# A change to a kernel

A Trainium2 kernel in raw Bass. Each change is traced through the code before it is run; then its result is given, and at the end why.

## The inputs

From the reference program:

~~~python
kernel_name = 'mk_gnn_resnorm_d4_gnn_r64_650d6b'
~~~

The reference program's inputs, by name, type and shape:

~~~text
x: float32 [100000, 48]
src: int32 [25000]
dst: int32 [25000]
edge_attr_40: float32 [25000, 40]
edge_type_8: int32 [25000]
edge_weight: float32 [25000]
edge_weight1: float32 [25000, 1]
node_type_119: int32 [100000]
node_vec: float32 [100000]
L0_gnn_W1: float32 [48, 40]
L0_gnn_b1: float32 [48]
L0_gnn_W2: float32 [48, 48]
L0_gnn_b2: float32 [48]
L0_gnn_emb: float32 [119, 32]
L0_gnn_adaptW: float32 [32, 32]
L0_gnn_gamma: float32 [48]
L0_gnn_beta: float32 [48]
L1_gnn_lap_coefs: float32 [11]
L1_gnn_mf_weights: float32 [1, 11, 1]
L2_gnn_W: float32 [48, 48]
L2_gnn_b: float32 [48]
L3_gnn_weight1: float32 [8, 48, 48]
L3_gnn_weight2: float32 [8, 48, 48]
L3_gnn_bias1: float32 [48]
L3_gnn_bias2: float32 [48]
~~~

## The kernel

This version passes the check below. Parts that the changes do not touch are left out, as marked.

~~~python
from contextlib import ExitStack
import numpy as np
import concourse.bass as bass
from concourse import mybir
from concourse.alu_op_type import AluOpType as ALU
ACT = mybir.ActivationFunctionType
AX = mybir.AxisListType
F32 = mybir.dt.float32
I32 = mybir.dt.int32
I16 = mybir.dt.int16
BF16 = mybir.dt.bfloat16
RMAX = bass.bass_isa.ReduceOp.max
P = 128
N = 100000
E = 25000
D = 48
# ... lines 17 to 21 left out
CUTOFF = 6.0
EPS = 1e-5
# ... lines 24 to 26 left out
NF = NP // P
# ... lines 28 to 39 left out
CH = 56
NC = NF // CH
PI = float(np.pi)
REFINED = 3
assert NP == P * NF and NF % (2 * CH) == 0 and SINK + GE <= NP
# ... lines 45 to 64 left out
def program(nc, a, out):
    with ExitStack() as ctx:
        def sb(name, shape, dt=F32):
            return ctx.enter_context(nc.sbuf_tensor(name, shape, dt))
# ... lines 69 to 77 left out
        agg0_t = table("agg0_t", NP, AW)
        pow_t = table("pow_t", 4 * NP, D)
        y_t = table("y_t", NP, D)
        agg2_t = table("agg2_t", NP, D)
        agg3_t = table("agg3_t", NP, D)
        x2_t = table("x2_t", NP, D)
        x3_t = table("x3_t", NP, D)
        edge_t = table("edge_t", EP + 1, 4)
        x1_t = pow_t[0:NP, :]
        ident = sb("ident", [P, P])
        iota_lo = sb("iota_lo", [P, LO], I16)
        earlier = sb("earlier", [P, 2, GE])
        zeros = sb("zeros", [P, FILL])
        bias3 = sb("bias3", [P, FILL])
        sink = sb("sink", [P, TB])
        src_i = sb("src_i", [P, T + TB], I32)
        dst_i = sb("dst_i", [P, T + TB], I32)
        src_f = sb("src_f", [P, T])
        dst_f = sb("dst_f", [P, T])
        kind_s = sb("kind_s", [P, T])
        srows = sb("srows", [P, T, 2])
        dist = sb("dist", [P, T])
        cutw = sb("cutw", [P, T])
        norm = sb("norm", [P, T])
        w1t = sb("w1t", [R, D])
        b1c = sb("b1c", [D, 1])
        w2b = sb("w2b", [D + 1, D])
        embt = sb("embt", [G, NEL])
        adwt = sb("adwt", [G, G])
        vmat = sb("vmat", [G, NEL])
        kindm = sb("kindm", [NEL, NEL])
# ... lines 109 to 114 stand in the diff
        wl2 = sb("wl2", [2 * D + 1, 2 * D])
        wr1 = sb("wr1", [D, NREL * D])
        br1 = sb("br1", [P, 3])
        wr2 = sb("wr2", [P, 3 * D])
        relc = sb("relc", [P, 3])
        b3b = sb("b3b", [P, D])
        s_ix = sem("indices_loaded")
        s_w = sem("weights_loaded")
        s_c = sem("constants_made")
        s_z = sem("zeros_made")
        s_agg0 = sem("agg0_cleared")
        s_pow = sem("power_tables_cleared")
        s_y = sem("filter_table_cleared")
        s_agg3 = sem("agg3_cleared")
        def piece(eng, tbl, tile, i, width, done):
            flat = tbl.rearrange("a b -> (a b)").rearrange("(p c) -> p c", p=P)
            eng.dma_start(flat[:, bass.ds(i * width, width)], tile[:, 0:width]).then_inc(done, 16)
        def pieces(tbl, width):
            assert tbl.shape[0] * tbl.shape[1] % (P * width) == 0 and width <= FILL
            return tbl.shape[0] * tbl.shape[1] // (P * width)
        WEIGHTS = [(w1t, "w1t"), (b1c, "b1"), (w2b, "w2b"), (embt, "embt"), (adwt, "adwt"),
                   (gammab, "gamma"), (betab, "beta"), (jac, "jacobi"), (coef[:, 0, :], "lap"),
                   (coef[:, 1, :], "mf"), (wl2, "wl2"), (wr1, "wr1"), (br1, "br1"),
                   (wr2, "wr2"), (relc, "relc"), (b3b, "b3"), (dist, "dist"), (norm, "norm")]
        BROADCAST = ("gamma", "beta", "jacobi", "lap", "mf", "b3")
        SR = 20
        with ExitStack() as ph, nc.Block() as block:
            def tmp(name, shape, dt=F32):
                return ph.enter_context(nc.sbuf_tensor(name, shape, dt))
            digit = tmp("digit", [P, 4, T], I32)
            digit_f = tmp("digit_f", [P, 4, T])
# ... lines 146 to 163 left out
            s_sq = sem("outdegree_root")
# ... lines 165 to 171 left out
            def _(sp):
# ... lines 173 to 182 left out
                for tbl, width, done in early:
                    for i in range(pieces(tbl, width)):
                        if k * T // total > 0:
                            sp.wait_ge(s_hot, k * T // total)
                        piece(sp, tbl, zeros, i, width, done)
# ... lines 188 to 191 left out
                sp.dma_start(indeg_t.rearrange("(h l) c -> h (l c)", h=HI), indeg[:, :]).then_inc(s_st, 16)
                sp.wait_ge(s_st, 32)
            @block.gpsimd
            def _(pool):
                pool.iota(iota_lo[:, :], pattern=[[1, LO]], base=0, channel_multiplier=0).then_inc(s_c, 1)
                pool.memset(ident[:, :], 0.0).then_inc(s_c, 1)
                pool.memset(earlier[:, :, :], 1.0).then_inc(s_c, 1)
                pool.iota(sink[:, :], pattern=[[0, TB // 2], [P, 2]], base=SINK, channel_multiplier=1,
                          allow_small_or_imprecise_dtypes=True).then_inc(s_c, 1)
                pool.wait_ge(s_c, 4)
                pool.affine_select(out=ident[:, :], in_=ident[:, :], compare_op=ALU.not_equal, fill=1.0,
                                   base=0, pattern=[[-1, P]], channel_multiplier=1).then_inc(s_c, 1)
                for u in range(2):
                    pool.affine_select(out=earlier[:, u, :], in_=earlier[:, u, :], compare_op=ALU.is_gt,
                                       fill=0.0, base=u * P, pattern=[[-1, GE]],
                                       channel_multiplier=1).then_inc(s_c, 1)
                with pool.Fori(0, T // (2 * SR)) as i:
                    for h in range(2):
                        pool.wait_ge(s_kst, i * 2 + h + 1)
                        pool.nop(nofuse=True)
                        for u in range(SR):
                            pool.indirect_dma_start(
                                out=ring[:, h, u:u + 1], out_offset=None, in_=a["kind"],
                                in_offset=bass.IndirectOffsetOnAxis(ap=stage[:, h, u:u + 1], axis=0),
                            ).then_inc(s_kg[h], 16)
            @block.vector
            def _(dve):
                n = [0]
                def link(ins):
                    n[0] += 1
# ... lines 222 to 227 stand in the diff
                    link(dve.tensor_scalar(digit[:, j, :], ids[:, 0:T], 10, None, ALU.logical_shift_right))
                    link(dve.tensor_scalar(digit[:, j + 1, :], ids[:, 0:T], LO - 1, None, ALU.bitwise_and))
                link(dve.tensor_copy(digit_f[:, :, :], digit[:, :, :]))
                link(dve.tensor_copy(src_f[:, :], src_i[:, 0:T]))
                link(dve.tensor_copy(dst_f[:, :], dst_i[:, 0:T]))
                dve.wait_ge(s_c, 7)
                dve.sem_inc(s_hotu, TB)
                with dve.Fori(0, NB) as i:
                    for u in range(TB):
                        for j in range(2):
                            if j == 0:
                                dve.wait_ge(s_hotu, i * TB + u + 1)
                            dve.tensor_scalar(hot_hi[:, u, j, :], iota_lo[:, 0:HI],
                                              digit_f[:, 2 * j, bass.ds(i * TB + u, 1)], None, ALU.is_equal)
                            ins = dve.tensor_scalar(hot_lo[:, u, j, :], iota_lo[:, :],
                                                    digit_f[:, 2 * j + 1, bass.ds(i * TB + u, 1)], None,
                                                    ALU.is_equal)
                        ins.then_inc(s_hot, 1)
                dve.wait_ge(s_w, 16 * len(WEIGHTS))
                link(dve.tensor_scalar(cutw[:, :], dist[:, :], CUTOFF, None, ALU.min))
                dve.sem_inc(s_cut, 1)
                dve.wait_ge(s_cut, 2)
                link(dve.tensor_scalar(cutw[:, :], cutw[:, :], 1.0, 0.5, ALU.add, ALU.mult))
                link(dve.tensor_scalar(dist[:, :], dist[:, :], CUTOFF, None, ALU.is_lt))
                link(dve.tensor_tensor(cutw[:, :], cutw[:, :], dist[:, :], ALU.mult))
                dve.wait_ge(s_m, 1)
                dve.tensor_copy(vmat[:, :], mat_p[0:G, 0:NEL]).then_inc(s_mc, 1)
                dve.wait_ge(s_m, 2)
                link(dve.tensor_copy(kindm[:, :], mat2_p[0:NEL, 0:NEL]))
                dve.wait_ge(s_coef, 1)
# ... lines 258 to 271 left out
                dve.sem_inc(s_sq, 1)
# ... lines 273 to 277 left out
                dve.wait_ge(s_sq, 2)
            @block.scalar
            def _(act):
# ... lines 281 to 297 left out
                act.activation(cutw[:, :], cutw[:, :], ACT.Sin, bias=halfpi[:, 0:1],
                               scale=-PI / CUTOFF).then_inc(s_cut, 1)
                act.activation(coef[:, 2, :], coef[:, 0, :], ACT.Tanh).then_inc(s_coef, 1)
                act.wait_ge(s_sq, 1)
                act.activation(srow[:, :, 1:2].rearrange("h l c -> h (l c)"), outdeg[:, :],
                               ACT.Sqrt).then_inc(s_sq, 1)
                act.wait_ge(s_sq, 2)
# ... lines 305 to 326 left out
        def later(i):
            return not isinstance(i, int) or i > 0
# ... lines 329 to 378 left out
        with ExitStack() as ph, nc.Block() as block:
# ... lines 380 to 444 left out
            def _(pool):
                pool.iota(iota_f[:, :], pattern=[[1, NEL]], base=0, channel_multiplier=0,
# ... lines 447 to 450 left out
            def _(act):
                def front(j):
# ... lines 453 to 455 left out
                    act.activation(hid[0:D, :], hid_p[0:D, :], ACT.Silu, bias=b1c[:, 0:1]).then_inc(s_hid, 1)
# ... lines 457 to 530 left out
            def _(dve):
# ... lines 532 to 544 left out
                def matrices(qj, s):
# ... lines 546 to 552 left out
                    for u in range(TB):
                        ins = dve.scalar_tensor_tensor(out=junk[:, u, :], in0=keys[:, s, u // 2, :],
                                                       scalar=src_f[:, bass.ds(j * TB + u, 1)],
                                                       in1=earlier[:, u % 2, :], op0=ALU.is_equal, op1=ALU.mult,
                                                       accum_out=rank[:, u:u + 1])
# ... lines 558 to 565 left out
                def step(q, s):
# ... lines 567 to 575 left out
                    for u in range(TB):
                        ins = dve.scalar_tensor_tensor(out=junk2[:, u, :], in0=iota_f[:, :],
                                                       scalar=kind_d[:, u:u + 1], in1=logit_p[:, s, u, 0:NEL],
                                                       op0=ALU.is_equal, op1=ALU.mult,
                                                       accum_out=logit[:, u:u + 1])
# ... lines 581 to 611 left out
        indeg_n = sb("indeg_n", [P, NF])
        cj_n = sb("cj_n", [P, NF])
        dinv_n = sb("dinv_n", [P, NF])
        none_n = sb("none_n", [P, NF])
        s_ld = [sem(f"nodes_loaded{s}") for s in range(2)]
        def loaded(dense, i):
            return i * 32 + (dense * (16 * NC) + 32)
        def nodes(tbl, c, width):
            return tbl.rearrange("(p f) d -> p (f d)", p=P)[:, bass.ds(c * (CH * width), CH * width)]
        def stream(sp, loads, stores, s_res, s_st):
            def load(c, s, tbl, width, tile):
                sp.dma_start(tile[:, s, :, :].rearrange("p f d -> p (f d)"),
                             nodes(tbl, c, width)).then_inc(s_ld[s], 16)
            def store(c, s):
                sp.wait_ge(s_res, c + 1)
                for tbl, width, tile in stores:
                    sp.dma_start(nodes(tbl, c, width),
                                 tile[:, s, :, :].rearrange("p f d -> p (f d)")).then_inc(s_st[s], 16)
            def step(q, s):
                c = q * 2 + s
                for tbl, width, tile, s_used, late in loads:
                    if late and not later(c) or isinstance(c, int) and c + 2 - late >= NC:
                        continue
                    sp.wait_ge(s_used, c + (1 - late))
                    load(c + (2 - late), (s + late) % 2, tbl, width, tile)
                if later(c):
                    store(c - 1, 1 - s)
            for c in range(2):
                for tbl, width, tile, _, _ in loads:
                    load(c, c, tbl, width, tile)
            chunks(sp, step)
            store(NC - 1, 1)
            for s in range(2):
                sp.wait_ge(s_st[s], 16 * len(stores) * (NC // 2))
        class Norm:
            s_cent = sem("norm_centred")
            s_sq = sem("norm_squared")
            s_var = sem("norm_variance")
            s_root = sem("norm_root")
            done = 0
            def __init__(self, x, sq, stat, per_chunk):
                self.x, self.sq, self.stat, self.per = x, sq, stat, per_chunk
                self.base = Norm.done
                Norm.done += per_chunk * NC
            def count(self, c, k):
                if self.per == 1:
                    return c + (self.base + 1)
                if k == 0:
                    return c * 2 + self.base if later(c) else self.base + 1
                return c * 2 + (self.base + (2 if isinstance(c, int) and c == NC - 1 else 3))
            def centre(self, dve, c, s, did, need, k):
                need(did(dve.tensor_reduce(self.stat[:, s, 0, :], self.x[:, s, :, :], AX.X, ALU.add)))
                need(did(dve.tensor_scalar(self.stat[:, s, 0, :], self.stat[:, s, 0, :], -1.0 / D, None,
                                           ALU.mult)))
                dve.tensor_tensor(self.x[:, s, :, :], self.x[:, s, :, :],
                                  self.stat[:, s, 0, :].unsqueeze(2).to_broadcast([P, CH, D]),
                                  ALU.add).then_inc(self.s_cent, 1)
            def variance(self, dve, c, s, did, need, k):
                dve.wait_ge(self.s_sq, self.count(c, k))
                need(did(dve.tensor_reduce(self.stat[:, s, 1, :], self.sq[:, s, :, :], AX.X, ALU.add)))
                dve.tensor_scalar(self.stat[:, s, 1, :], self.stat[:, s, 1, :], 1.0 / D, EPS, ALU.mult,
                                  ALU.add).then_inc(self.s_var, 1)
            def scale(self, dve, c, s, did, need, k, out):
                dve.wait_ge(self.s_root, self.count(c, k))
                need(did(dve.reciprocal(self.stat[:, s, 2, :], self.stat[:, s, 2, :])))
                return dve.tensor_tensor(out[:, s, :, :], self.x[:, s, :, :],
                                         self.stat[:, s, 2, :].unsqueeze(2).to_broadcast([P, CH, D]), ALU.mult)
# ... lines 679 to 684 stand in the diff
        def chunks(eng, step, n=None):
            step(0, 0)
            step(0, 1)
            first = n[0] if n else 0
            with eng.Fori(1, NC // 2 - 1) as q:
                if n:
                    n[1] = (q - 1) * n[2]
                step(q, 0)
                step(q, 1)
            if n:
                assert n[0] == first + n[2], n[0] - first
                n[:2] = [first, (NC // 2 - 2) * n[2]]
            step(NC // 2 - 1, 0)
            step(NC // 2 - 1, 1)
        def chain_of(dve, s_v, n):
            def did(ins):
                n[0] += 1
                ins.then_inc(s_v, 1)
                return n[0]
            def need(k):
                dve.wait_ge(s_v, n[1] + k)
            return did, need
        with ExitStack() as ph, nc.Block() as block:
            def tmp(name, shape, dt=F32):
                return ph.enter_context(nc.sbuf_tensor(name, shape, dt))
            xin = tmp("d0_x", [P, 2, CH, XW])
            agg = tmp("d0_agg", [P, 2, CH, AW])
            x = tmp("d0_sum", [P, 2, CH, D])
            sq = tmp("d0_sq", [P, 2, CH, D])
            stat = tmp("d0_stat", [P, 2, 3, CH])
            stage = tmp("sr_stage", [P, 2, SR], I32)
            ring = tmp("sr_ring", [P, 2, SR, 2])
            ln = Norm(x, sq, stat, 2)
            s_st = [sem(f"d0_stored{s}") for s in range(2)]
            s_used = sem("d0_features_used")
            s_aggu = sem("d0_sums_used")
            s_sc = sem("d0_scaled")
            s_aff = sem("d0_gamma_beta")
            s_res = sem("d0_result")
            s_v = sem("d0_chain")
            s_n = sem("node_degrees")
            s_nr = sem("node_roots")
            s_stage = sem("source_index_staged")
            s_got = [sem(f"source_rows_got{h}") for h in range(2)]
            s_kept = sem("source_rows_kept")
            @block.sync
            def _(sp):
                sp.dma_start(indeg_n[:, :], indeg_t.rearrange("(p f) c -> p (f c)", p=P)).then_inc(s_n, 16)
                stream(sp, [(agg0_t, AW, agg, s_aggu, 0), (xz_t.bitcast(F32), XW, xin, s_used, 1)],
                       [(x1_t, D, sq)], s_res, s_st)
            @block.gpsimd
            def _(pool):
                def keep(h, at):
                    pool.nop(nofuse=True)
                    pool.tensor_copy(srows[:, :, :].rearrange("p t c -> p (t c)")[:, at],
                                     ring[:, h, :, :].rearrange("p t c -> p (t c)")).then_inc(s_kept, 1)
                def gather(h, at):
                    pool.nop(nofuse=True)
                    pool.tensor_copy(stage[:, h, :], src_i[:, at]).then_inc(s_stage, 1)
                def fetch(h):
                    pool.nop(nofuse=True)
                    for u in range(SR):
                        pool.indirect_dma_start(
                            out=ring[:, h, u, :], out_offset=None, in_=srow_t,
                            in_offset=bass.IndirectOffsetOnAxis(ap=stage[:, h, u:u + 1], axis=0),
                        ).then_inc(s_got[h], 16)
# ... lines 751 to 766 left out
            def _(act):
                act.wait_ge(s_nr, 1)
                act.activation(cj_n[:, :], cj_n[:, :], ACT.Sqrt).then_inc(s_nr, 1)
                def step(q, s):
                    c = q * 2 + s
                    ln.square(act, c, s, 0)
                    if later(c):
                        ln.square(act, c - 1, 1 - s, 1)
                    ln.root(act, c, s, 0)
                    if later(c):
                        ln.root(act, c - 1, 1 - s, 1)
                    act.wait_ge(s_sc, c + 1)
                    for d in range(D):
                        ins = act.activation(x[:, s, :, d], x[:, s, :, d], ACT.Identity,
                                             bias=betab[:, d:d + 1], scale=gammab[:, d:d + 1])
                    ins.then_inc(s_aff, 1)
                chunks(act, step)
                ln.square(act, NC - 1, 1, 1)
                ln.root(act, NC - 1, 1, 1)
            @block.vector
            def _(dve):
                n = [0, 0, 2 * 13]
                did, need = chain_of(dve, s_v, n)
                def again(c, s):
# ... lines 791 to 793 left out
                    ln.centre(dve, c, s, did, need, 1)
                def finish(c, s):
                    ln.scale(dve, c, s, did, need, 1, sq).then_inc(s_res, 1)
                def step(q, s):
# ... lines 798 to 801 left out
                    need(did(dve.tensor_scalar(stat[:, s, 0, :], agg[:, s, :, D], 1e-8, None, ALU.max)))
                    need(did(dve.reciprocal(stat[:, s, 1, :], stat[:, s, 0, :])))
                    need(did(dve.tensor_tensor(x[:, s, :, :], agg[:, s, :, 0:D],
                                               stat[:, s, 1, :].unsqueeze(2).to_broadcast([P, CH, D]),
# ... lines 806 to 810 left out
                    ln.centre(dve, c, s, did, need, 0)
                    if later(c):
                        again(c - 1, 1 - s)
                    ln.variance(dve, c, s, did, need, 0)
                    if later(c):
                        ln.variance(dve, c - 1, 1 - s, did, need, 1)
                    ln.scale(dve, c, s, did, need, 0, x).then_inc(s_sc, 1)
# ... lines 818 to 827 left out
                again(NC - 1, 1)
                ln.variance(dve, NC - 1, 1, did, need, 1)
                finish(NC - 1, 1)
                dve.wait_ge(s_kept, T // SR)
        with ExitStack() as ph, nc.Block() as block:
# ... lines 833 to 853 left out
            count = tmp("count", [P, 1])
# ... lines 855 to 916 left out
            s_root = sem("p_first_weights")
            H2 = 2
            class Levels:
                def __init__(self, eng, tag):
                    self.eng = eng
                    self.reg = {x: eng.alloc_register(f"{tag}_{x}") for x in ("n", "c", "m", "b")}
                    eng.wait_ge(s_nx, 1)
                    for x, v in (("c", 0), ("b", 0)):
                        eng.reg_mov(self.reg[x], v)
                    self.first = self.sizes()
# ... lines 927 to 947 left out
            def _(pool):
                pool.iota(ebase[:, :], pattern=[[0, 1]], base=TOP - EP, channel_multiplier=T,
                          allow_small_or_imprecise_dtypes=True).then_inc(s_lv, 1)
                pool.iota(edge[:, :, 3:4].rearrange("p t c -> p (t c)"), pattern=[[1, T]], base=0,
# ... lines 952 to 967 left out
                def add(tbl, idx, rows, done, u):
                    pool.indirect_dma_start(
                        out=tbl, out_offset=bass.IndirectOffsetOnAxis(ap=idx[:, u:u + 1], axis=0),
                        in_=rows[:, u, :], in_offset=None, compute_op=ALU.add).then_inc(done, 16)
# ... lines 972 to 976 left out
                def power(k, refine):
# ... lines 978 to 984 left out
                    with pool.Fori(0, n) as i:
# ... lines 986 to 990 left out
                        for g in range(2):
# ... lines 992 to 994 left out
                            for tbl, idx, rows, done, ready, sent in (
# ... lines 996 to 1000 left out
                                pool.wait_ge(done, (c + i) * 64 + 32 * g)
                                pool.nop(nofuse=True)
                                for u in (2 * g, 2 * g + 1):
                                    add(tbl, idx, rows, done, u)
# ... lines 1005 to 1037 left out
            def _(act):
# ... lines 1039 to 1047 left out
                act.wait_ge(s_root, 1)
                act.activation(w_k[:, :], w_k[:, :], ACT.Sqrt).then_inc(s_root, 1)
                def power(k, refine):
# ... lines 1051 to 1056 left out
                    with act.Fori(0, n) as i:
# ... lines 1058 to 1069 left out
                        act.activation(rows_y[:, :, :], sum_p[:, :, 0:D], ACT.Copy,
                                       scale=qcur[:, 0:1]).then_inc(s_ry, 1)
# ... lines 1072 to 1091 left out
            def _(pe):
                pe.wait_ge(s_cnt, 1)
                pe.transpose(cnt_p[0:1, 0:P], count[:, 0:1], ident[:, :]).then_inc(s_cntt, 1)
                lv = Levels(pe, "pe")
                def power(k, refine):
# ... lines 1097 to 1109 left out
                    if refine:
                        pe.wait_ge(s_cnt, k + 2)
                        pe.nop(nofuse=True)
                        pe.transpose(cnt_p[0:1, 0:P], count[:, 0:1], ident[:, :]).then_inc(s_cntt, 1)
# ... lines 1114 to 1120 left out
            def _(dve):
# ... lines 1122 to 1132 left out
                def size_and_sort(k):
                    chain(dve.tensor_scalar(live[:, 0:T], key[:, :], 0.5, None, ALU.is_gt))
                    dve.tensor_reduce(count[:, :], live[:, 0:T], AX.X, ALU.add).then_inc(s_cnt, 1)
# ... lines 1136 to 1197 left out
                dve.reciprocal(w_k[:, :], lst[:, :, 2]).then_inc(s_root, 1)
                dve.wait_ge(s_root, 2)
                def power(k, refine):
# ... lines 1201 to 1211 left out
                    with dve.Fori(0, n) as i:
# ... lines 1213 to 1221 left out
                        for u in range(TB):
                            kg = keys[:, 2 * (u // 2):2 * (u // 2) + 2, :].rearrange("p a b -> p (a b)")
                            ins = dve.scalar_tensor_tensor(out=junk[:, u, :], in0=kg, scalar=dkey[:, u:u + 1],
                                                           in1=earlier[:, u % 2, :], op0=ALU.is_equal,
                                                           op1=ALU.mult, accum_out=rank[:, u:u + 1])
# ... lines 1227 to 1253 left out
                    if refine:
                        with dve.Fori(0, n) as i:
                            resume()
                            for h in range(2):
                                dve.wait_ge(s_fg[h], (c + i) * (16 * H2) + 16 * H2)
                                for u in range(H2):
                                    ins = dve.tensor_scalar(fjunk[:, h, u, :], fring[:, h, u, :], 0.0, 0.0,
                                                            ALU.is_equal, ALU.add, accum_out=fcount[:, h, u:u + 1])
                                chain(ins)
                                dve.sem_inc(s_ff, 1)
                                chain(dve.tensor_copy(zero_in[:, bass.ds(i * TB + h * H2, H2)], fcount[:, h, :]))
                            settle()
                        resume()
                        chain(dve.scalar_tensor_tensor(out=key[:, :], in0=zero_in[:, 0:T], scalar=D - 0.5,
                                                       in1=ttop[:, 0:T], op0=ALU.is_lt, op1=ALU.mult))
                        dve.nop(nofuse=True)
                        chain(dve.tensor_scalar(sizes_f[:, 2:3], sizes_f[:, 0:1],
                                                level[0:1, bass.ds(k + 2 * K, 1)], 1.0, ALU.mult, ALU.max))
                        size_and_sort(k + 1)
                        build(lv.sizes(), c + n)
                        chain(dve.reciprocal(w_k[:, :], lst[:, :, 2]))
                        settle()
                with dve.Fori(0, REFINED) as k:
                    power(k, True)
                with dve.Fori(REFINED, K) as k:
                    power(k, False)
        with ExitStack() as ph, nc.Block() as block:
            def tmp(name, shape, dt=F32):
                return ph.enter_context(nc.sbuf_tensor(name, shape, dt))
            xin = tmp("d1_x", [P, 2, CH, D])
            yin = tmp("d1_y", [P, 2, CH, D])
            x = tmp("d1_sum", [P, 2, CH, D])
            own = tmp("d1_own", [P, 2, CH, D])
            sq = tmp("d1_sq", [P, 2, CH, D])
            stat = tmp("d1_stat", [P, 2, 3, CH])
            ln = Norm(x, sq, stat, 1)
            s_st = [sem(f"d1_stored{s}") for s in range(2)]
            s_used = sem("d1_inputs_used")
            s_res = sem("d1_result")
            s_v = sem("d1_chain")
            @block.sync
            def _(sp):
                stream(sp, [(x1_t, D, xin, s_used, 0), (y_t, D, yin, s_used, 0)], [(x2_t, D, sq), (agg2_t, D, own)],
                       s_res, s_st)
            @block.scalar
# ... lines 1299 to 1312 stand in the diff
                    dve.tensor_tensor(
                        own[:, s, :, :], sq[:, s, :, :],
                        none_n[:, bass.ds((q * 2 + s) * CH, CH)].unsqueeze(2).to_broadcast([P, CH, D]),
                        ALU.mult).then_inc(s_res, 1)
                def step(q, s):
                    c = q * 2 + s
                    if later(q):
                        dve.wait_ge(s_res, c - 1)
                    dve.wait_ge(s_ld[s], loaded(1, q))
                    need(did(dve.tensor_tensor(
                        yin[:, s, :, :], yin[:, s, :, :],
                        dinv_n[:, bass.ds(c * CH, CH)].unsqueeze(2).to_broadcast([P, CH, D]), ALU.mult)))
                    need(did(dve.scalar_tensor_tensor(
                        out=x[:, s, :, :].rearrange("p f d -> p (f d)"),
# ... lines 1327 to 1341 stand in the diff
            def tmp(name, shape, dt=F32):
                return ph.enter_context(nc.sbuf_tensor(name, shape, dt))
            keys = tmp("e2_keys", [P, 2, TB // 2, GE], I32)
            same = tmp("e2_same", [P, 2, TB, GE])
            junk = tmp("e2_junk", [P, TB, GE])
            rank = tmp("e2_rank", [P, TB])
            sidx = tmp("e2_sidx", [P, 2, TB], I32)
            gidx = tmp("e2_gidx", [P, 2, TB], I32)
            xg = tmp("e2_xg", [P, 2, TB, D])
            msg = tmp("e2_msg", [P, TB, D])
            rows = tmp("e2_rows", [P, 2, TB, D])
            sum_p = ph.enter_context(nc.psum_tensor("e2_sum", [P, TB, 128], F32))
            s_key = [sem(f"e2_keys_loaded{s}") for s in range(2)]
            s_gx = [sem(f"e2_rows_got{s}") for s in range(2)]
            s_gi = sem("e2_gather_index")
            s_same = sem("e2_same")
            s_si = sem("e2_scatter_index")
            s_msg = sem("e2_messages")
            s_sum = sem("e2_sums")
            s_rows = sem("e2_rows_ready")
            s_add = [sem(f"e2_added{s}") for s in range(2)]
            s_v = sem("e2_chain")
            @block.sync
            def _(sp):
                sp.sem_inc(s_same, 1)
                def turn(q):
                    for s in range(2):
                        i = q * 2 + s
                        sp.wait_ge(s_same, i)
                        sp.dma_start(keys[:, s, :, :].rearrange("p a b -> p (a b)"),
                                     a["dst_rows"][bass.ds(i, 1), :].partition_broadcast(P)).then_inc(s_key[s], 16)
# ... lines 1373 to 1414 left out
            def _(dve):
# ... lines 1416 to 1421 left out
                def matrices(qj, s):
# ... lines 1423 to 1429 left out
                    for u in range(TB):
                        ins = dve.scalar_tensor_tensor(out=junk[:, u, :], in0=keys[:, s, u // 2, :],
                                                       scalar=dst_f[:, bass.ds(j * TB + u, 1)],
                                                       in1=earlier[:, u % 2, :], op0=ALU.is_equal, op1=ALU.mult,
                                                       accum_out=rank[:, u:u + 1])
# ... lines 1435 to 1451 left out
                            srows[:, bass.ds(i * TB + u, 1), 1:2].rearrange("p a b -> p (a b)"), None, ALU.mult)
                    chain(ins)
                    dve.sem_inc(s_msg, 1)
                    if exists(i + 1):
                        matrices(q + s, 1 - s)
                matrices(0, 0)
                step(0, 0)
                step(0, 1)
                first = n[0]
                with dve.Fori(1, NB // 2 - 2) as q:
                    n[:] = [first, (q - 1) * (2 * STEPS)]
                    step(q, 0)
                    step(q, 1)
                    assert n[0] == first + 2 * STEPS
                n[:] = [first, (NB // 2 - 3) * (2 * STEPS)]
                for i in range(NB - 4, NB):
                    step(i // 2, i % 2)
                for s in range(2):
                    dve.wait_ge(s_add[s], NB // 2 * 64)
        with ExitStack() as ph, nc.Block() as block:
            def tmp(name, shape, dt=F32):
                return ph.enter_context(nc.sbuf_tensor(name, shape, dt))
            def ptmp(name, shape, dt=F32):
                return ph.enter_context(nc.psum_tensor(name, shape, dt))
            NG = CH // 8
            xin = tmp("d2_x", [P, 2, CH, D])
            agg = tmp("d2_agg", [P, 2, CH, D])
            x = tmp("d2_sum", [P, 2, CH, D])
            sq = tmp("d2_sq", [P, 2, CH, D])
            stat = tmp("d2_stat", [P, 2, 3, CH])
            ht = tmp("d2_turned", [2 * D + 1, 2, 4 * P])
            ht_p = ptmp("d2_turned_p", [P, 512])
            hw_p = ptmp("d2_product", [P, NG, 512])
            ln = Norm(x, sq, stat, 1)
            s_st = [sem(f"d2_stored{s}") for s in range(2)]
            s_used = sem("d2_inputs_used")
            s_res = sem("d2_result")
            s_v = sem("d2_chain")
            s_h = sem("d2_h")
            s_ht = sem("d2_turned")
            s_hc = sem("d2_turned_copied")
            s_hw = sem("d2_product")
            s_hr = sem("d2_product_used")
            @block.sync
            def _(sp):
                stream(sp, [(x2_t, D, xin, s_used, 0), (agg2_t, D, agg, s_used, 0)], [(x3_t, D, sq)], s_res, s_st)
            @block.tensor
            def _(pe):
                def turn(c, s, g):
                    if g == 0:
                        pe.wait_ge(s_h, c + 2)
                    if g > 0 or later(c):
                        pe.wait_ge(s_hc, c * NG + g)
                    pe.nop(nofuse=True)
                    for j in range(4):
                        pair = agg[:, s, 8 * g + 2 * j:8 * g + 2 * j + 2, :].rearrange("p f d -> p (f d)")
                        ins = pe.transpose(ht_p[0:2 * D, j * P:(j + 1) * P], pair, ident[:, :])
                    ins.then_inc(s_ht, 1)
                def product(c, s, g):
                    pe.wait_ge(s_hc, c * NG + (g + 1))
                    if later(c):
                        pe.wait_ge(s_hr, c * NG + (g + 1 - NG))
                    pe.nop(nofuse=True)
                    for j in range(4):
                        ins = pe.matmul(hw_p[:, g, 2 * D * j:2 * D * (j + 1)], ht[:, (s + g) % 2, j * P:(j + 1) * P],
                                        wl2[:, :], start=True, stop=True)
                    ins.then_inc(s_hw, 1)
# ... lines 1519 to 1528 left out
            def _(act):
                def step(q, s):
                    c = q * 2 + s
                    for g in range(NG):
# ... lines 1533 to 1536 left out
                        if g == 4 and later(c):
                            ln.square(act, c - 1, 1 - s, 0)
                            ln.root(act, c - 1, 1 - s, 0)
                chunks(act, step)
                ln.square(act, NC - 1, 1, 0)
                ln.root(act, NC - 1, 1, 0)
            @block.vector
            def _(dve):
                n = [0, 0, 2 * 4]
                did, need = chain_of(dve, s_v, n)
                def scaled(q, s):
                    dve.wait_ge(s_ld[s], loaded(2, q))
                    dve.tensor_tensor(
                        agg[:, s, :, :], agg[:, s, :, :],
                        cj_n[:, bass.ds((q * 2 + s) * CH, CH)].unsqueeze(2).to_broadcast([P, CH, D]),
                        ALU.mult).then_inc(s_h, 1)
                def step(q, s):
                    c = q * 2 + s
                    if not isinstance(c, int) or c + 1 < NC:
# ... lines 1556 to 1571 left out
                    ln.centre(dve, c, s, did, need, 0)
                    ln.variance(dve, c, s, did, need, 0)
                    ln.scale(dve, c, s, did, need, 0, sq).then_inc(s_res, 1)
# ... lines 1575 to 1577 left out
        with ExitStack() as ph, nc.Block() as block:
# ... lines 1579 to 1635 left out
            def _(act):
# ... lines 1637 to 1642 left out
                def hidden(j):
                    for b in range(NJ):
                        act.wait_ge(s_hp, j * NJ + (b + 1))
                        act.wait_ge(s_hm, j + 1)
                        act.activation(hr[:, b, :], h_p[:, b, :], ACT.Relu, bias=br1[:, b:b + 1]).then_inc(s_hr, 1)
# ... lines 1648 to 1767 left out
                        masks(q + s, 1 - s)
                        index(q + s, 1 - s)
                    dve.wait_ge(s_sum, i + 2)
                    if later(q):
                        dve.wait_ge(s_add[s], q * 64)
                    dve.tensor_reduce(rows[:, s, :, :],
                                      sum_p[:, :, 0:3 * D].rearrange("p t (k d) -> p t d k", k=3), AX.X,
                                      ALU.add).then_inc(s_rows, 1)
                dve.sem_inc(s_msg, 1)
                dve.sem_inc(s_rows, 1)
                matrices(0, 0)
                masks(0, 0)
                index(0, 0)
                step(0, 0)
                step(0, 1)
                first = n[0]
                with dve.Fori(1, NB // 2 - 2) as q:
                    n[:] = [first, (q - 1) * (2 * STEPS)]
                    step(q, 0)
                    step(q, 1)
                    assert n[0] == first + 2 * STEPS
                n[:] = [first, (NB // 2 - 3) * (2 * STEPS)]
                for i in range(NB - 4, NB):
                    step(i // 2, i % 2)
                for s in range(2):
                    dve.wait_ge(s_add[s], NB // 2 * 64)
        with ExitStack() as ph, nc.Block() as block:
            def tmp(name, shape, dt=F32):
                return ph.enter_context(nc.sbuf_tensor(name, shape, dt))
            xin = tmp("d3_x", [P, 2, CH, D])
            agg = tmp("d3_agg", [P, 2, CH, D])
            x = tmp("d3_sum", [P, 2, CH, D])
            sq = tmp("d3_sq", [P, 2, CH, D])
            stat = tmp("d3_stat", [P, 2, 3, CH])
            ln = Norm(x, sq, stat, 1)
            s_st = [sem(f"d3_stored{s}") for s in range(2)]
            s_used = sem("d3_inputs_used")
            s_res = sem("d3_result")
            s_v = sem("d3_chain")
            @block.sync
            def _(sp):
                stream(sp, [(x3_t, D, xin, s_used, 0), (agg3_t, D, agg, s_used, 0)], [(out, D, sq)], s_res, s_st)
            @block.scalar
# ... lines 1811 to 1824 stand in the diff
                def step(q, s):
                    c = q * 2 + s
                    if later(q):
                        dve.wait_ge(s_res, c - 1)
                    dve.wait_ge(s_ld[s], loaded(3, q))
                    need(did(dve.scalar_tensor_tensor(
                        out=x[:, s, :, :].rearrange("p f d -> p (f d)"),
# ... lines 1832 to 1846 stand in the diff
def arrange(inputs):
    get = {k: np.asarray(v) for k, v in inputs.items()}
    f32, i32 = np.float32, np.int32
    xz = np.zeros((NP, XW), i32)
    xz[:N, 0:D] = get["x"].view(i32)
    xz[:N, D] = get["node_vec"].view(i32)
    xz[:N, D + 1] = get["node_type_119"]
    kind = np.zeros(NP, i32)
    kind[:N] = get["node_type_119"]
    def edges(v, fill=0):
        full = np.zeros((EP,) + v.shape[1:], v.dtype)
        full[:E] = v
        if len(v.shape) == 1 and fill:
            full[E:] = fill
        return full.reshape((P, T) + v.shape[1:])
    def columns(v):
        return np.concatenate([v, np.zeros((P, TB), v.dtype)], 1)
    def by_step(v):
        return np.ascontiguousarray(v.T).reshape(NB, TB * P)
    src = edges(get["src"].astype(i32), SPARE_SRC)
    dst = edges(get["dst"].astype(i32), SPARE_DST)
    ea = edges(get["edge_attr_40"])
    rel = edges(get["edge_type_8"].astype(i32))
    w2 = get["L2_gnn_W"]
    wl2 = np.zeros((2 * D + 1, 2 * D), f32)
    wl2[:D, :D] = w2.T
    wl2[D:2 * D, D:] = w2.T
    wl2[2 * D] = np.tile(get["L2_gnn_b"], 2)
    wr1, wr2, br1 = get["L3_gnn_weight1"], get["L3_gnn_weight2"], get["L3_gnn_bias1"]
    return {
        "xz": xz, "kind": kind[:, None],
# ... lines 1878 to 1907 left out
~~~

## The check

Each version is built for the chip and then run in the instruction-level simulator with its race detector on. The run must end, and the outputs must be finite and agree with the reference within bounds. A version can fail by a data race, a semaphore race, a deadlock, NaN or inf, wrong values, a read of memory that it has not written, or a refusal by the build. The simulator fills memory that was never written with NaN and refuses most reads of bytes that still belong to an earlier tile. The race detector takes semaphore waits and drains, with what follows from them, as order. Queue order serves between TensorE's matmuls and transposes, except in the row-tile case below; on another engine it does not order a compute instruction's write after an earlier compute instruction's read, whatever the distance. It also counts as data races, when nothing orders them, two engines on one PSUM bank and 32-partition quadrant, reads included; two matmuls from different row tiles of one tiling mode into one bank and quadrant; and two Pool instructions in which different Q7 cores both read or both write the same 16 partitions, the cores being counted from each operand's start partition. A wait on an engine's compute instruction covers its earlier compute instructions. Most reads of SBUF or PSUM bytes last written under another tensor's name are refused, padding included.

## Change 1, to the kernel above

~~~diff
--- before.py
+++ after.py
@@ -109,6 +109,7 @@
         gammab = sb("gammab", [P, D])
         betab = sb("betab", [P, D])
         halfpi = sb("halfpi", [P, 1])
+        eps = sb("eps", [P, 1])
         jac = sb("jac", [P, (K + 1) * (K + 1)])
         coef = sb("coef", [P, 6, K + 1])
         qk = sb("qk", [P, K + 2])
@@ -222,6 +223,7 @@
                     ins.then_inc(s_dig, 1)
                     dve.wait_ge(s_dig, n[0])
                 dve.memset(zeros[:, :], 0.0).then_inc(s_z, 1)
+                dve.memset(eps[:, :], EPS)
                 dve.memset(halfpi[:, :], PI / 2).then_inc(s_z, 1)
                 dve.wait_ge(s_ix, 32)
                 for j, ids in ((0, src_i), (2, dst_i)):
@@ -679,6 +681,15 @@
             def square(self, act, c, s, k):
                 act.wait_ge(self.s_cent, self.count(c, k))
                 act.activation(self.sq[:, s, :, :], self.x[:, s, :, :], ACT.Square).then_inc(self.s_sq, 1)
+            def square_sums(self, act, c, s, k):
+                act.wait_ge(self.s_cent, self.count(c, k))
+                for f in range(CH):
+                    ins = act.activation(self.sq[:, s, f, :], self.x[:, s, f, :], ACT.Square,
+                                         accum_out=self.stat[:, s, 1, f:f + 1])
+                ins.then_inc(self.s_sq, 1)
+                act.wait_ge(self.s_sq, self.count(c, k))
+                act.activation(self.stat[:, s, 2, :], self.stat[:, s, 1, :], ACT.Sqrt, bias=eps[:, 0:1],
+                               scale=1.0 / D).then_inc(self.s_root, 1)
             def root(self, act, c, s, k):
                 act.wait_ge(self.s_var, self.count(c, k))
                 act.activation(self.stat[:, s, 2, :], self.stat[:, s, 1, :], ACT.Sqrt).then_inc(self.s_root, 1)
@@ -1299,14 +1310,11 @@
             def _(act):
                 def step(q, s):
                     c = q * 2 + s
-                    if later(c):
-                        ln.root(act, c - 1, 1 - s, 0)
-                    ln.square(act, c, s, 0)
+                    ln.square_sums(act, c, s, 0)
                 chunks(act, step)
-                ln.root(act, NC - 1, 1, 0)
             @block.vector
             def _(dve):
-                n = [0, 0, 2 * 7]
+                n = [0, 0, 2 * 6]
                 did, need = chain_of(dve, s_v, n)
                 def finish(q, s):
                     need(did(ln.scale(dve, q * 2 + s, s, did, need, 0, sq)))
@@ -1327,15 +1335,12 @@
                         in0=xin[:, s, :, :].rearrange("p f d -> p (f d)"), scalar=qk[:, K + 1:K + 2],
                         in1=yin[:, s, :, :].rearrange("p f d -> p (f d)"), op0=ALU.mult, op1=ALU.add)))
                     dve.sem_inc(s_used, 1)
-                    if later(c):
-                        ln.variance(dve, c - 1, 1 - s, did, need, 0)
                     if later(q):
                         dve.wait_ge(s_st[s], q * 32)
                     ln.centre(dve, c, s, did, need, 0)
                     if later(c):
                         finish(q - 1 + s, 1 - s)
                 chunks(dve, step, n)
-                ln.variance(dve, NC - 1, 1, did, need, 0)
                 finish(NC // 2 - 1, 1)
         own_rows = sb("own_rows", [P, T], I32)
         with ExitStack() as ph, nc.Block() as block:
@@ -1811,14 +1816,11 @@
             def _(act):
                 def step(q, s):
                     c = q * 2 + s
-                    if later(c):
-                        ln.root(act, c - 1, 1 - s, 0)
-                    ln.square(act, c, s, 0)
+                    ln.square_sums(act, c, s, 0)
                 chunks(act, step)
-                ln.root(act, NC - 1, 1, 0)
             @block.vector
             def _(dve):
-                n = [0, 0, 2 * 5]
+                n = [0, 0, 2 * 4]
                 did, need = chain_of(dve, s_v, n)
                 def finish(c, s):
                     ln.scale(dve, c, s, did, need, 0, sq).then_inc(s_res, 1)
@@ -1832,15 +1834,12 @@
                         in0=agg[:, s, :, :].rearrange("p f d -> p (f d)"), scalar=0.0,
                         in1=xin[:, s, :, :].rearrange("p f d -> p (f d)"), op0=ALU.max, op1=ALU.add)))
                     dve.sem_inc(s_used, 1)
-                    if later(c):
-                        ln.variance(dve, c - 1, 1 - s, did, need, 0)
                     if later(q):
                         dve.wait_ge(s_st[s], q * 16)
                     ln.centre(dve, c, s, did, need, 0)
                     if later(c):
                         finish(c - 1, 1 - s)
                 chunks(dve, step, n)
-                ln.variance(dve, NC - 1, 1, did, need, 0)
                 finish(NC - 1, 1)
 def power_table(k):
     return 0 if k == 0 else 3 if k == 1 else 1 + k % 2
~~~

### Trace

**Step 1. The hunks in order.**
- Hunk 1 adds `eps`, an SBUF tensor `[P, 1]` F32.
- Hunk 2 adds `dve.memset(eps[:, :], EPS)` between the memsets of `zeros` and `halfpi`. It carries no increment.
- Hunk 3 adds `Norm.square_sums`. It makes CH = 56 Square activations with `accum_out` into `stat[:, s, 1, f]`, one `s_sq` increment, an ACT wait on `s_sq`, and a Sqrt into `stat[:, s, 2, :]` with one `s_root` increment.
- Hunk 4 (d1, ACT) replaces `ln.root` and `ln.square` by `square_sums` and drops the final `root`. In the same block, `n` goes from 2 * 7 to 2 * 6.
- Hunk 5 (d1, DVE) drops both `ln.variance` calls.
- Hunks 6 and 7 do the same for d3, with `n` going from 2 * 5 to 2 * 4.

**Step 2. `eps`.** Is the unsignalled memset visible to ACT before the first Sqrt in d1? ACT passes `act.wait_ge(self.s_cent, ...)` first. `s_cent` is incremented by a DVE compute instruction far later than the memset, and a wait on an engine's compute instruction covers that engine's earlier compute instructions. The bytes are written under the name `eps`, and nothing else writes them. `bias=eps[:, 0:1]` is a `[128,1]` pointer operand, which the Trainium skill's ScalarE page allows, along with an immediate scale and an accumulator output. The `s_z` total is unchanged, since the new memset has no increment. The tensor is four bytes per partition before padding, so space growth is small.

**Step 3. The order inside `square_sums`.** The 56 activations write distinct rows of `sq` and distinct columns of `stat[:, s, 1, :]`. The last carries `then_inc(self.s_sq, 1)`, and ACT then waits `count(c, k)`, which with `per == 1` is `c + base + 1`. Sqrt reads all 56 columns after that wait, and the wait covers the earlier 55. The formula is Sqrt(sum / D + EPS), the same value `variance` followed by `root` gave.

**Step 4. Reuse of the buffers in d1.** Take c = 2, s = 0.
- ACT writes `stat[:, 0, 1, f]` again, and the earlier reader is the Sqrt of c = 0 on ACT. Queue order does not order that write after that read. DVE's step 1 ends with `finish` for chunk 0, whose `scale` waits `s_root` at count(0). DVE's `centre(2)` then increments `s_cent`, on which ACT waits.
- `stat[:, 0, 2, :]` is read by the `scale` of chunk 0, which `need(did(...))` completes before `centre(2)`.
- `sq[:, 0]` is read by the stores of chunk 0. DVE's kept line `dve.wait_ge(s_st[s], q * 32)` stands before `centre(2)`.
- `x[:, 0]` is rewritten in step 2 after `finish` of chunk 0 has waited `s_root`, so ACT's reads of it are over.

The same chain holds for a middle chunk and for the last, whose `finish(NC // 2 - 1, 1)` waits on its Sqrt. No race appears in d1.

**Step 5. The DVE chain counts.** In d1 a full step makes these `did` calls: the multiply by `dinv_n`, the scalar_tensor_tensor, two in `centre`, the reciprocal, and the scale. That is 6, so 2 * 6 = 12 per loop trip, as the assertion in `chunks` requires. Step (0, 0) has 4 and step (0, 1) has 6, which makes `first` 10. In d3 a full step has one scalar_tensor_tensor, two in `centre` and one reciprocal, which is 4, so 2 * 4 agrees.

**Step 6. The class-wide semaphores.** `s_cent`, `s_sq`, `s_var` and `s_root` are made in the body of `class Norm`, so all four `ln` objects share them. Each object takes `self.base = Norm.done`, and then `Norm.done += per_chunk * NC`.

NF must be a multiple of 2 * CH = 112 with 128 * NF above N = 100000. The line that defines `NP` is left out; 784 is the smallest fit, giving NC = 14. The argument needs only the symbol NC. The bases are d0: 0, d1: 2NC, d2: 3NC, d3: 4NC, or 0, 28, 42 and 56 for NC = 14.

Does each block still raise every semaphore by its share?
- `s_cent`: `centre` is kept in every block, so yes.
- `s_sq`: once per chunk from `square_sums` in d1, so d1 supplies NC.
- `s_root`: once per chunk from the Sqrt in `square_sums`, so d1 supplies NC.
- `s_var`: the only increment printed is in `variance`, and both calls in d1 are gone. The replacement never touches `s_var`, so d1 supplies 0 where it supplied NC before.

**Step 7. Who waits on `s_var` afterwards?** d2 is not changed. Its ACT step still calls `ln.root(act, c - 1, 1 - s, 0)`, and `root` does `act.wait_ge(self.s_var, self.count(c, k))`. For chunk 0 of d2, count is 0 + 3NC + 1, which is 43 for NC = 14.

d0 runs `variance` twice per chunk, so it leaves 2NC = 28. d1 adds none. In d2, DVE's step 0 runs `ln.centre`, then `ln.variance`, which brings `s_var` to 29, then `ln.scale`, which waits `s_root` at count(0) = 43. `s_root` stands at 28 + 14 = 42 after d1.

The 43rd `s_root` increment comes from ACT's `root` for chunk 0, which waits for `s_var` 43 while it is 29. DVE cannot reach its next `variance` because it sits in `scale`. Even all NC variances of d2 would reach only 42.

**Step 8. Could an unseen line raise `s_var`?** The changed d1 bodies on ACT and DVE are printed, and d1's SP queue is the `stream` call alone. The left-out lines of d2 are unchanged. In the former version d1's NC variances made the count exact, so a surplus elsewhere would have let `root` pass before its own variance.

**Step 9. d3.** d3 waits on `s_sq`, `s_root` and `s_cent` only, all of which keep their full counts. Its `finish` ends with `s_res`, and the kept `dve.wait_ge(s_res, c - 1)` covers the reuse. Nothing else is found there, and the run would not get that far.

**Step 10. Weighing.** The d1 rewrite is ordered and its values are right. The fault lies in d2, which counts on d1's share of the shared `s_var`. ACT and DVE stop on each other at d2's first chunk on every schedule, and no race was found before that point. The forecast is a deadlock.

Verdict before the run: it deadlocks (chance of passing: 3 in 100).

### Result

The version deadlocked.

~~~text
DeadlockException: Deadlock detected!
simulate(): machine quiescent with 16 timeline(s) still parked — deadlock:
  core 0 I-6364: parked on SemWait { wait: SyncWait { sync_type: semaphore, id: 220, ant_name: Some("d2_inputs_used"), wait_mode: sem_ge_imm, wait_value: Some(2), wait_reg: None }, receive_overhead_ns: 0 }
  core 0 I-6593: parked on SemWait { wait: SyncWait { sync_type: semaphore, id: 225, ant_name: Some("d2_turned_copied"), wait_mode: sem_ge_imm, wait_value: Some(13), wait_reg: None }, receive_overhead_ns: 12 }
  core 0 I-7114: parked on SemWait { wait: SyncWait { sync_type: semaphore, id: 150, ant_name: Some("norm_variance"), wait_mode: sem_ge_imm, wait_value: Some(43), wait_reg: None }, receive_overhead_ns: 8 }
  core 0 I-7310: parked on SemWait { wait: SyncWait { sync_type: semaphore, id: 151, ant_name: Some("norm_root"), wait_mode: sem_ge_imm, wait_value: Some(43), wait_reg: None }, receive_overhead_ns: 7 }
[cut]
~~~

## Trying a fix

Steps 6 and 7 found it: ACT is parked on `norm_variance` 43 and DVE on `norm_root` 43, because d1 no longer supplies its NC increments. This repair supplies them before d2.

~~~diff
--- before.py
+++ after.py
@@ -1342,4 +1342,5 @@
                         finish(q - 1 + s, 1 - s)
                 chunks(dve, step, n)
+                dve.sem_inc(ln.s_var, NC)
                 finish(NC // 2 - 1, 1)
         own_rows = sb("own_rows", [P, T], I32)
~~~

With d1's NC increments restored, the first variance of d2 brings `s_var` to 3 * NC + 1, which is 43, and every later `root` wait matches its own variance. Nothing in d1 waits on `s_var`, and the added increment does not enter the `did` count. The remaining risks are an unordered count between blocks and a fault in d2 or d3 hidden by the deadlock; neither is apparent, since d3's chain mirrors d1's. Chance of passing: 88 in 100.

The patched version passed the check.

The run confirms that the added `dve.sem_inc(ln.s_var, NC)` ends the deadlock and that the check finds no second fault behind it; the patched version was not run on a chip. It cures the fault and keeps the whole change, with no wait added. It gives up `s_var` as a count of variances alone. A separate base for `s_var` in `Norm.__init__` and `root` is another place to mend.

## Why change 1 failed

The rule comes from the code: `count` offsets each wait on a shared cumulative semaphore by `self.base`, so every earlier block has to raise that semaphore by its share. Before the change, `ln.variance` in d1 supplied it. A chip would hang too: the Trainium skill's page on debugging hangs names an unsatisfiable set of semaphore waits as a cause of hangs.

The trace in hindsight. The forecast was right, and steps 6 and 7 decided it. The result settles two open doubts. The printed waits equal 3 * 14 + 1, so the fitted NC = 14 of step 6 holds. Step 8's inference that no unseen line raises `s_var` by the missing 14 is borne out by the parked wait. The chain counts of step 5 recount to 4, 6 and 12 in d1 and to 8 per trip in d3. The patched version keeps `square_sums` as written and passes, which agrees with the order that step 3 found inside it.

To carry over. When a change removes a block's increments of a semaphore that later blocks share, compare, for each semaphore separately, the absolute values that the unchanged later blocks wait for with the increments that remain.
